# A change to a kernel

A Trainium2 kernel in raw Bass. Each change is traced through the code before it is run; then its result is given, and at the end why.

## The inputs

From the reference program:

~~~python
kernel_name = 'mk_adaln_ffn_d1_seqx_r8_55236c'
_drawn_inputs = setup_inputs
def setup_inputs(seed: int=0):
    np.random.seed(seed)
    _w = jnp.asarray
    def _rec_inputs():
        import jax
        import jax.numpy as jnp
        _rk = jax.random.key(seed)
        x = -7.109e-05 + 0.9999 * jax.random.normal(jax.random.fold_in(_rk, 1), (128, 32, 512), jnp.float32)
        _lenS = 32 - jax.random.randint(jax.random.fold_in(_rk, 7), (128,), 0, max(1, 32 // 4) + 1, jnp.int32)
        _lenS2 = 32 - jax.random.randint(jax.random.fold_in(_rk, 8), (128,), 0, max(1, 32 // 4) + 1, jnp.int32)
        itok_B_0_15 = jax.random.randint(jax.random.fold_in(_rk, 11), (128,), 0, 16, jnp.int32)
        return (x, itok_B_0_15)
    x, itok_B_0_15 = _rec_inputs()
    def _L0_cond_setup():
        import jax, jax.numpy as jnp
        import numpy as np
        B, C, T = (64, 32, 512)
        S, D = (16, 32)
        key = jax.random.key(seed)
        k1, k2, k3 = jax.random.split(key, 3)
        x = jax.random.normal(k1, (B, C, T), dtype=jnp.float32)
        condition = jax.random.randint(k2, (B,), 0, S, dtype=jnp.int64)
        bound = float(np.sqrt(6.0 / C))
        weights = jax.random.uniform(k3, (S, C, D), dtype=jnp.float32, minval=-bound, maxval=bound)
        return {'x': x, 'condition': condition, 'weights': weights}
    _L0_cond_all = _L0_cond_setup()
    _L0_cond_in = {k: v for k, v in _L0_cond_all.items() if k in ('weights',)}
    del _L0_cond_all
    def _L0_ffn_setup():
        import jax, jax.numpy as jnp
        import numpy as np
        C_CLAMP = 0.5
        EPS = 1e-06
        key = jax.random.key(seed)
        ks = jax.random.split(key, 6)
        B_, S, D, O, R, E = (4, 256, 512, 512, 16, 8)
        x = jax.random.normal(ks[0], (B_, S, D), dtype=jnp.float32)
        W = jax.random.normal(ks[1], (O, D), dtype=jnp.float32) * (1.0 / np.sqrt(D))
        b = jax.random.normal(ks[2], (O,), dtype=jnp.float32) * 0.01
        A = jax.random.normal(ks[3], (E, D, R), dtype=jnp.float32) * (1.0 / np.sqrt(D))
        Bm = jax.random.normal(ks[4], (E, R, O), dtype=jnp.float32) * (1.0 / np.sqrt(R))
        p_scores = jax.random.uniform(ks[5], (E,), dtype=jnp.float32)
        return {'x': x, 'W': W, 'b': b, 'A': A, 'B': Bm, 'p_scores': p_scores}
    _L0_ffn_all = _L0_ffn_setup()
    _L0_ffn_in = {k: v for k, v in _L0_ffn_all.items() if k in ('W', 'b', 'A', 'B', 'p_scores')}
    del _L0_ffn_all
    return {'x': x, 'itok_B_0_15': itok_B_0_15, 'L0_cond_weights': _L0_cond_in['weights'], 'L0_ffn_W': _L0_ffn_in['W'], 'L0_ffn_b': _L0_ffn_in['b'], 'L0_ffn_A': _L0_ffn_in['A'], 'L0_ffn_B': _L0_ffn_in['B'], 'L0_ffn_p_scores': _L0_ffn_in['p_scores']}
def setup_inputs(seed=0):
    import zlib
    import numpy as np
    out = dict(_drawn_inputs(seed))
    spreads = {}
    factors = {'L0_ffn_b': 8.0}
    for name, (base, spread) in spreads.items():
        noise = np.random.default_rng([zlib.crc32(name.encode()), seed]).standard_normal(out[name].shape)
        drawn = base * np.exp(spread * noise) if base else spread * noise
        out[name] = jnp.asarray(drawn.astype(out[name].dtype))
    for name, factor in factors.items():
        out[name] = (out[name] * factor).astype(out[name].dtype)
    return out
~~~

## The kernel

This version passes the check below.

~~~python
from contextlib import ExitStack
import concourse.bass as bass
from concourse import mybir
F32 = mybir.dt.float32
F32R = mybir.dt.float32r
I32 = mybir.dt.int32
ALU = mybir.AluOpType
ACT = mybir.ActivationFunctionType
P = 128
TILES = 2
CLAMP = 0.5
EPS = 1e-6
def adaln_ffn(nc, x, cond, cond_w, w_t, bias, a_t, b_lora, p_scores, out):
    batches, chan, feat = x.shape
    nbatch = P // chan
    rows = batches * chan
    steps = rows // (P * TILES)
    K = feat // P
    O = w_t.shape[1]
    R = a_t.shape[1]
    experts = p_scores.shape[0]
    assert O == feat and R == P and nbatch * chan == P and steps % 2 == 0 and steps >= 6
    x_rows = x.rearrange("b c t -> (b c) t")
    out_rows = out.rearrange("b c t -> (b c) t")
    mix_rows = cond_w.rearrange("s c d -> (s c) d")
    with ExitStack() as ctx:
        def sb(name, shape, dt=F32):
            return ctx.enter_context(nc.sbuf_tensor(name, shape, dt))
        def psum(name, shape):
            return ctx.enter_context(nc.psum_tensor(name, shape, F32))
        def sem(name):
            return ctx.enter_context(nc.semaphore(name))
        def slots(make, name, n, *a):
            return [make(f"{name}{i}", *a) for i in range(n)]
        w_raw = sb("w_raw", [P, K, O])
        w_hi = sb("w_hi", [P, K, O], F32R)
        w_lo = sb("w_lo", [P, K, O], F32R)
        a_raw = sb("a_raw", [P, K, R])
        a_hi = sb("a_hi", [P, K, R], F32R)
        a_lo = sb("a_lo", [P, K, R], F32R)
        b_raw = sb("b_raw", [P, O])
        b_scaled = sb("b_scaled", [P, O])
        b_hi = sb("b_hi", [P, O], F32R)
        b_lo = sb("b_lo", [P, O], F32R)
        p_col = sb("p_col", [P, 1])
        bias_all = sb("bias_all", [P, O])
        cond_row = sb("cond_row", [1, batches], I32)
        mix = slots(sb, "mix", 2, [P, TILES * P])
        x_sb = [slots(sb, f"x_sb{par}_", TILES, [P, feat]) for par in range(2)]
        ht_hi = sb("ht_hi", [P, K, TILES * P], F32R)
        ht_lo = sb("ht_lo", [P, K, TILES * P], F32R)
        ut_hi = sb("ut_hi", [P, TILES * P], F32R)
        ut_lo = sb("ut_lo", [P, TILES * P], F32R)
        z_sb = slots(sb, "z_sb", TILES, [P, O])
        resid = slots(sb, "resid", TILES, [P, O])
        out_sb = slots(sb, "out_sb", TILES, [P, O])
        z_squares = slots(sb, "z_squares", TILES, [P, O])
        m_squares = slots(sb, "m_squares", TILES, [P, O])
        sumsq = slots(sb, "sumsq", TILES, [P, 2])
        norms = slots(sb, "norms", TILES, [P, 2])
        gam = slots(sb, "gam", TILES, [P, 3])
        h_ps = slots(psum, "h_ps", TILES, [P, K, P])
        z_ps = slots(psum, "z_ps", TILES, [P, O])
        m_ps = slots(psum, "m_ps", TILES, [P, O])
        u_ps = psum("u_ps", [P, TILES * P])
        cond_in = sem("cond_in")
        w_in = slots(sem, "w_in", K)
        a_in = sem("a_in")
        b_in = sem("b_in")
        p_in = sem("p_in")
        bias_in = sem("bias_in")
        mix_in = slots(sem, "mix_in", 2)
        x_in = [slots(sem, f"x_in{par}_", TILES) for par in range(2)]
        stored = slots(sem, "stored", TILES)
        mix_zeroed = sem("mix_zeroed")
        w_hi_done = sem("w_hi_done")
        w_lo_done = sem("w_lo_done")
        a_hi_done = sem("a_hi_done")
        a_lo_done = sem("a_lo_done")
        b_scaled_done = sem("b_scaled_done")
        b_hi_done = sem("b_hi_done")
        b_lo_done = sem("b_lo_done")
        h_done = slots(sem, "h_done", TILES)
        ht_hi_done = slots(sem, "ht_hi_done", TILES)
        ht_lo_done = slots(sem, "ht_lo_done", TILES)
        z_done = slots(sem, "z_done", TILES)
        z_biased = slots(sem, "z_biased", TILES)
        z_squared = slots(sem, "z_squared", TILES)
        resid_done = slots(sem, "resid_done", TILES)
        u_done = sem("u_done")
        ut_hi_done = sem("ut_hi_done")
        ut_lo_done = sem("ut_lo_done")
        m_done = slots(sem, "m_done", TILES)
        m_squared = slots(sem, "m_squared", TILES)
        norms_done = slots(sem, "norms_done", TILES)
        gam_part = slots(sem, "gam_part", TILES)
        gam_clamped = slots(sem, "gam_clamped", TILES)
        out_done = slots(sem, "out_done", TILES)
        block = ctx.enter_context(nc.Block())
        def wait_freed(eng, freed, count):
            if not (isinstance(count, int) and count == 0):
                eng.wait_ge(freed, count)
        def pairs(eng, step):
            for par in range(2):
                step(par, 0, par, True, True)
            with eng.Fori(1, steps // 2 - 1) as pair:
                for par in range(2):
                    step(2 * pair + par, pair, par, True, True)
            last = steps // 2 - 1
            for par in range(2):
                step(2 * last + par, last, par, par == 0, False)
        @block.sync
        def _(sp):
            def load_x(s, par, j):
                sp.dma_start(x_sb[par][j][:, :], x_rows[bass.ds((s * TILES + j) * P, P), :])\
                    .then_inc(x_in[par][j], 16)
            def load_mix(s, par):
                for n in range(TILES * nbatch):
                    lo = n % nbatch * chan
                    which = sp.value_load(cond_row[0:1, bass.ds(s * TILES * nbatch + n, 1)],
                                          min_val=0, max_val=cond_w.shape[0] - 1)
                    sp.dma_start(mix[par][lo:lo + chan, n * chan:(n + 1) * chan],
                                 mix_rows[bass.ds(which * chan, chan), :]).then_inc(mix_in[par], 16)
            sp.dma_start(cond_row[:, :], cond.rearrange("(a b) -> a b", a=1)).then_inc(cond_in, 16)
            for j in range(TILES):
                load_x(0, 0, j)
            sp.wait_ge(cond_in, 16)
            sp.wait_ge(mix_zeroed, 2)
            load_mix(0, 0)
            for j in range(TILES):
                load_x(1, 1, j)
            load_mix(1, 1)
            def step(s, pair, par, has_next, has_after_next):
                if has_after_next:
                    sp.wait_ge(h_done[TILES - 1], s + 1)
                    load_mix(s + 2, par)
                    for j in range(TILES):
                        sp.wait_ge(resid_done[j], s + 1)
                        load_x(s + 2, par, j)
                for j in range(TILES):
                    sp.wait_ge(out_done[j], s + 1)
                    sp.dma_start(out_rows[bass.ds((s * TILES + j) * P, P), :], out_sb[j][:, :])\
                        .then_inc(stored[j], 16)
            pairs(sp, step)
            for j in range(TILES):
                sp.wait_ge(stored[j], 16 * steps)
        @block.gpsimd
        def _(pool):
            for par in range(2):
                nc.gpsimd.memset(mix[par][:, :], 0.0).then_inc(mix_zeroed, 1)
            def step(s, pair, par, has_next, has_after_next):
                for j in range(TILES):
                    pool.wait_ge(z_biased[j], s + 1)
                    wait_freed(pool, out_done[j], s)
                    pool.wait_ge(x_in[par][j], 16 * pair + 16)
                    nc.gpsimd.tensor_tensor(resid[j][:, :], z_sb[j][:, :], x_sb[par][j][:, :], ALU.add)\
                        .then_inc(resid_done[j], 1)
            pairs(pool, step)
        @block.scalar
        def _(act):
            nc.scalar.preload_act_table(ACT.Sqrt)
            act.dma_start(w_raw[:, 0, :], w_t[0:P, :]).then_inc(w_in[0], 16)
            act.dma_start(w_raw[:, 1, :], w_t[P:2 * P, :]).then_inc(w_in[1], 16)
            act.dma_start(a_raw[:, :, :], a_t.rearrange("(k p) r -> p k r", p=P)).then_inc(a_in, 16)
            for k in range(2, K):
                act.dma_start(w_raw[:, k, :], w_t[k * P:(k + 1) * P, :]).then_inc(w_in[k], 16)
            act.dma_start(b_raw[:, :], b_lora).then_inc(b_in, 16)
            with nc.allow_non_contiguous_dma(reason="one score for each partition, once"):
                act.dma_start(p_col[:, :], p_scores.rearrange("(e a) -> e a", a=1)
                              .unsqueeze(1).to_broadcast([experts, P // experts, 1])).then_inc(p_in, 16)
            act.dma_start(bias_all[:, :], bias.rearrange("(a o) -> a o", a=1).to_broadcast([P, O]))\
                .then_inc(bias_in, 16)
            def split_ht(j, s):
                act.wait_ge(h_done[j], s + 1)
                nc.scalar.copy(ht_hi[:, :, j * P:(j + 1) * P], h_ps[j][:, :, :]).then_inc(ht_hi_done[j], 1)
            for k in range(K):
                act.wait_ge(w_in[k], 16)
                nc.scalar.copy(w_hi[:, k, :], w_raw[:, k, :]).then_inc(w_hi_done, 1)
                if k == 0:
                    split_ht(0, 0)
                if k == 1:
                    split_ht(1, 0)
                if k == 2:
                    act.wait_ge(a_in, 16)
                    nc.scalar.copy(a_hi[:, :, :], a_raw[:, :, :]).then_inc(a_hi_done, 1)
            act.wait_ge(b_scaled_done, 1)
            nc.scalar.copy(b_hi[:, :], b_scaled[:, :]).then_inc(b_hi_done, 1)
            def step(s, pair, par, has_next, has_after_next):
                def square_z(j):
                    act.wait_ge(z_biased[j], s + 1)
                    wait_freed(act, out_done[j], s)
                    nc.scalar.activation(z_squares[j][:, :], z_sb[j][:, :], ACT.Square,
                                         accum_out=sumsq[j][:, 0:1]).then_inc(z_squared[j], 1)
                def square_m(j):
                    act.wait_ge(m_done[j], s + 1)
                    nc.scalar.activation(m_squares[j][:, :], m_ps[j][:, :], ACT.Square,
                                         accum_out=sumsq[j][:, 1:2]).then_inc(m_squared[j], 1)
                def norms_of(j):
                    act.wait_ge(z_squared[j], s + 1)
                    act.wait_ge(m_squared[j], s + 1)
                    nc.scalar.activation(norms[j][:, :], sumsq[j][:, :], ACT.Sqrt).then_inc(norms_done[j], 1)
                square_z(0)
                act.wait_ge(u_done, s + 1)
                nc.scalar.copy(ut_hi[:, :], u_ps[:, :]).then_inc(ut_hi_done, 1)
                if has_next:
                    split_ht(0, s + 1)
                square_z(1)
                square_m(0)
                norms_of(0)
                if has_next:
                    split_ht(1, s + 1)
                square_m(1)
                norms_of(1)
            pairs(act, step)
        @block.vector
        def _(dve):
            def split_ht(j, s):
                dve.wait_ge(ht_hi_done[j], s + 1)
                at = slice(j * P, (j + 1) * P)
                nc.vector.tensor_tensor(ht_lo[:, :, at], h_ps[j][:, :, :], ht_hi[:, :, at].bitcast(F32),
                                        ALU.subtract).then_inc(ht_lo_done[j], 1)
            for k in range(K):
                dve.wait_ge(w_hi_done, k + 1)
                nc.vector.tensor_tensor(w_lo[:, k, :], w_raw[:, k, :], w_hi[:, k, :].bitcast(F32),
                                        ALU.subtract).then_inc(w_lo_done, 1)
                if k == 0:
                    split_ht(0, 0)
                if k == 1:
                    split_ht(1, 0)
                if k == 2:
                    dve.wait_ge(a_hi_done, 1)
                    nc.vector.tensor_tensor(a_lo[:, :, :], a_raw[:, :, :], a_hi[:, :, :].bitcast(F32),
                                            ALU.subtract).then_inc(a_lo_done, 1)
            dve.wait_ge(b_in, 16)
            dve.wait_ge(p_in, 16)
            nc.vector.tensor_scalar(b_scaled[:, :], b_raw[:, :], p_col[:, 0:1], None, ALU.mult)\
                .then_inc(b_scaled_done, 1)
            dve.wait_ge(b_hi_done, 1)
            nc.vector.tensor_tensor(b_lo[:, :], b_scaled[:, :], b_hi[:, :].bitcast(F32), ALU.subtract)\
                .then_inc(b_lo_done, 1)
            dve.wait_ge(bias_in, 16)
            def step(s, pair, par, has_next, has_after_next):
                def add_bias(j):
                    dve.wait_ge(z_done[j], s + 1)
                    wait_freed(dve, z_squared[j], s)
                    wait_freed(dve, resid_done[j], s)
                    nc.vector.tensor_tensor(z_sb[j][:, :], z_ps[j][:, :], bias_all[:, :], ALU.add)\
                        .then_inc(z_biased[j], 1)
                def output(j):
                    dve.wait_ge(norms_done[j], s + 1)
                    nc.vector.tensor_scalar(gam[j][:, 0:1], norms[j][:, 1:2], EPS, None, ALU.add)\
                        .then_inc(gam_part[j], 1)
                    dve.wait_ge(gam_part[j], 3 * s + 1)
                    nc.vector.reciprocal(gam[j][:, 1:2], gam[j][:, 0:1]).then_inc(gam_part[j], 1)
                    dve.wait_ge(gam_part[j], 3 * s + 2)
                    nc.vector.scalar_tensor_tensor(out=gam[j][:, 2:3], in0=norms[j][:, 0:1], scalar=CLAMP,
                                                   in1=gam[j][:, 1:2], op0=ALU.mult, op1=ALU.mult)\
                        .then_inc(gam_part[j], 1)
                    dve.wait_ge(gam_part[j], 3 * s + 3)
                    nc.vector.tensor_scalar(gam[j][:, 0:1], gam[j][:, 2:3], 1.0, None, ALU.min)\
                        .then_inc(gam_clamped[j], 1)
                    dve.wait_ge(gam_clamped[j], s + 1)
                    dve.wait_ge(resid_done[j], s + 1)
                    wait_freed(dve, stored[j], 16 * s)
                    nc.vector.scalar_tensor_tensor(out=out_sb[j][:, :], in0=m_ps[j][:, :],
                                                   scalar=gam[j][:, 0:1], in1=resid[j][:, :],
                                                   op0=ALU.mult, op1=ALU.add).then_inc(out_done[j], 1)
                add_bias(0)
                dve.wait_ge(ut_hi_done, s + 1)
                nc.vector.tensor_tensor(ut_lo[:, :], u_ps[:, :], ut_hi[:, :].bitcast(F32), ALU.subtract)\
                    .then_inc(ut_lo_done, 1)
                if has_next:
                    split_ht(0, s + 1)
                add_bias(1)
                output(0)
                if has_next:
                    split_ht(1, s + 1)
                output(1)
            pairs(dve, step)
        @block.tensor
        def _(pe):
            def mix_channels(j, pair, par):
                pe.wait_ge(x_in[par][j], 16 * pair + 16)
                pe.wait_ge(mix_in[par], 16 * TILES * nbatch * (pair + 1))
                for k in range(K):
                    last = nc.tensor.matmul(h_ps[j][:, k, :], x_sb[par][j][:, k * P:(k + 1) * P],
                                            mix[par][:, j * P:(j + 1) * P], start=True, stop=True)
                last.then_inc(h_done[j], 1)
            for j in range(TILES):
                mix_channels(j, 0, 0)
            def step(s, pair, par, has_next, has_after_next):
                def product_z(j):
                    pe.wait_ge(ht_hi_done[j], s + 1)
                    pe.wait_ge(ht_lo_done[j], s + 1)
                    wait_freed(pe, z_biased[j], s)
                    rows_j = slice(j * P, (j + 1) * P)
                    for k in range(K):
                        pe.wait_ge(w_lo_done, k + 1)
                        nc.tensor.matmul(z_ps[j][:, :], ht_hi[:, k, rows_j], w_hi[:, k, :],
                                         start=(k == 0), stop=False)
                        nc.tensor.matmul(z_ps[j][:, :], ht_hi[:, k, rows_j], w_lo[:, k, :],
                                         start=False, stop=False)
                        last = nc.tensor.matmul(z_ps[j][:, :], ht_lo[:, k, rows_j], w_hi[:, k, :],
                                                start=False, stop=(k == K - 1))
                    last.then_inc(z_done[j], 1)
                def product_u():
                    pe.wait_ge(ht_hi_done[1], s + 1)
                    pe.wait_ge(ht_lo_done[1], s + 1)
                    pe.wait_ge(a_lo_done, 1)
                    for k in range(K):
                        nc.tensor.matmul(u_ps[:, :], a_hi[:, k, :], ht_hi[:, k, :], start=(k == 0), stop=False)
                        nc.tensor.matmul(u_ps[:, :], a_hi[:, k, :], ht_lo[:, k, :], start=False, stop=False)
                        last = nc.tensor.matmul(u_ps[:, :], a_lo[:, k, :], ht_hi[:, k, :],
                                                start=False, stop=(k == K - 1))
                    last.then_inc(u_done, 1)
                def product_m(j):
                    pe.wait_ge(ut_hi_done, s + 1)
                    pe.wait_ge(ut_lo_done, s + 1)
                    pe.wait_ge(b_lo_done, 1)
                    wait_freed(pe, out_done[j], s)
                    rows_j = slice(j * P, (j + 1) * P)
                    nc.tensor.matmul(m_ps[j][:, :], ut_hi[:, rows_j], b_hi[:, :], start=True, stop=False)
                    nc.tensor.matmul(m_ps[j][:, :], ut_hi[:, rows_j], b_lo[:, :], start=False, stop=False)
                    nc.tensor.matmul(m_ps[j][:, :], ut_lo[:, rows_j], b_hi[:, :], start=False, stop=True)\
                        .then_inc(m_done[j], 1)
                product_z(0)
                product_u()
                if has_next:
                    mix_channels(0, pair + par, 1 - par)
                product_z(1)
                product_m(0)
                if has_next:
                    mix_channels(1, pair + par, 1 - par)
                product_m(1)
            pairs(pe, step)
def kernel(x, itok_B_0_15, L0_cond_weights, L0_ffn_W, L0_ffn_b, L0_ffn_A, L0_ffn_B, L0_ffn_p_scores):
    import numpy as np
    import concourse.bacc as bacc
    from concourse.bass_utils import run_bass_kernel_spmd
    nc = bacc.Bacc("TRN2", target_bir_lowering=False, num_devices=1)
    feat = L0_ffn_W.shape[1]
    a = np.asarray(L0_ffn_A)
    b = np.asarray(L0_ffn_B)
    arrays = {
        "x": np.ascontiguousarray(x),
        "cond": np.ascontiguousarray(itok_B_0_15),
        "cond_w": np.ascontiguousarray(L0_cond_weights),
        "w_t": np.ascontiguousarray(np.asarray(L0_ffn_W).T),
        "bias": np.ascontiguousarray(L0_ffn_b),
        "a_t": np.ascontiguousarray(a.transpose(1, 0, 2).reshape(feat, -1)),
        "b_lora": np.ascontiguousarray(b.reshape(-1, b.shape[-1])),
        "p_scores": np.ascontiguousarray(L0_ffn_p_scores),
    }
    args = [nc.dram_tensor(f"in_{n}", v.shape, mybir.dt.from_np(v.dtype), kind="ExternalInput").ap()
            for n, v in arrays.items()]
    out = nc.dram_tensor("out_0", arrays["x"].shape, F32, kind="ExternalOutput").ap()
    adaln_ffn(nc, *args, out)
    r = run_bass_kernel_spmd(nc, [{f"in_{n}": v for n, v in arrays.items()}], core_ids=[0])
    return r.results[0]["out_0"]
~~~

## The check

Each version is built for the chip and then run in the instruction-level simulator with its race detector on. The run must end, and the outputs must be finite and agree with the reference within bounds. A version can fail by a data race, a semaphore race, a deadlock, NaN or inf, wrong values, a read of memory that it has not written, or a refusal by the build. The simulator fills memory that was never written with NaN and refuses most reads of bytes that still belong to an earlier tile. The race detector takes semaphore waits and drains, with what follows from them, as order. Queue order serves between TensorE's matmuls and transposes, except in the row-tile case below; on another engine it does not order a compute instruction's write after an earlier compute instruction's read, whatever the distance. It also counts as data races, when nothing orders them, two engines on one PSUM bank and 32-partition quadrant, reads included; two matmuls from different row tiles of one tiling mode into one bank and quadrant; and two Pool instructions in which different Q7 cores both read or both write the same 16 partitions, the cores being counted from each operand's start partition. A wait on an engine's compute instruction covers its earlier compute instructions. Most reads of SBUF or PSUM bytes last written under another tensor's name are refused, padding included.

## Change 1, to the kernel above

~~~diff
--- before.py
+++ after.py
@@ -14,7 +14,8 @@
     batches, chan, feat = x.shape
     nbatch = P // chan
     rows = batches * chan
-    steps = rows // (P * TILES)
+    tiles = rows // P
+    steps = tiles // TILES
     K = feat // P
     O = w_t.shape[1]
     R = a_t.shape[1]
@@ -44,8 +45,14 @@
         b_lo = sb("b_lo", [P, O], F32R)
         p_col = sb("p_col", [P, 1])
         bias_all = sb("bias_all", [P, O])
-        cond_row = sb("cond_row", [1, batches], I32)
-        mix = slots(sb, "mix", 2, [P, TILES * P])
+        cond_all = sb("cond_all", [P, tiles, nbatch], I32)
+        part_col = sb("part_col", [P, 1], I32)
+        cond_scaled = sb("cond_scaled", [P, tiles], I32)
+        mix_index = sb("mix_index", [P, tiles], I32)
+        index_now = slots(sb, "index_now", TILES, [P, 1], I32)
+        own_block = sb("own_block", [P, nbatch, chan])
+        mix_row = slots(sb, "mix_row", TILES, [P, chan])
+        mix = slots(sb, "mix", TILES, [P, nbatch, chan])
         x_sb = [slots(sb, f"x_sb{par}_", TILES, [P, feat]) for par in range(2)]
         ht_hi = sb("ht_hi", [P, K, TILES * P], F32R)
         ht_lo = sb("ht_lo", [P, K, TILES * P], F32R)
@@ -69,10 +76,14 @@
         b_in = sem("b_in")
         p_in = sem("p_in")
         bias_in = sem("bias_in")
-        mix_in = slots(sem, "mix_in", 2)
+        mix_row_in = slots(sem, "mix_row_in", TILES)
         x_in = [slots(sem, f"x_in{par}_", TILES) for par in range(2)]
         stored = slots(sem, "stored", TILES)
-        mix_zeroed = sem("mix_zeroed")
+        block_zeroed = sem("block_zeroed")
+        block_set = sem("block_set")
+        part_done = sem("part_done")
+        cond_scaled_done = sem("cond_scaled_done")
+        mix_index_done = sem("mix_index_done")
         w_hi_done = sem("w_hi_done")
         w_lo_done = sem("w_lo_done")
         a_hi_done = sem("a_hi_done")
@@ -80,6 +91,8 @@
         b_scaled_done = sem("b_scaled_done")
         b_hi_done = sem("b_hi_done")
         b_lo_done = sem("b_lo_done")
+        index_done = slots(sem, "index_done", TILES)
+        mix_done = slots(sem, "mix_done", TILES)
         h_done = slots(sem, "h_done", TILES)
         ht_hi_done = slots(sem, "ht_hi_done", TILES)
         ht_lo_done = slots(sem, "ht_lo_done", TILES)
@@ -114,26 +127,13 @@
             def load_x(s, par, j):
                 sp.dma_start(x_sb[par][j][:, :], x_rows[bass.ds((s * TILES + j) * P, P), :])\
                     .then_inc(x_in[par][j], 16)
-            def load_mix(s, par):
-                for n in range(TILES * nbatch):
-                    lo = n % nbatch * chan
-                    which = sp.value_load(cond_row[0:1, bass.ds(s * TILES * nbatch + n, 1)],
-                                          min_val=0, max_val=cond_w.shape[0] - 1)
-                    sp.dma_start(mix[par][lo:lo + chan, n * chan:(n + 1) * chan],
-                                 mix_rows[bass.ds(which * chan, chan), :]).then_inc(mix_in[par], 16)
-            sp.dma_start(cond_row[:, :], cond.rearrange("(a b) -> a b", a=1)).then_inc(cond_in, 16)
-            for j in range(TILES):
-                load_x(0, 0, j)
-            sp.wait_ge(cond_in, 16)
-            sp.wait_ge(mix_zeroed, 2)
-            load_mix(0, 0)
-            for j in range(TILES):
-                load_x(1, 1, j)
-            load_mix(1, 1)
+            sp.dma_start(cond_all[:, :, :].rearrange("p t n -> p (t n)"),
+                         cond.rearrange("(a b) -> a b", a=1).to_broadcast([P, batches])).then_inc(cond_in, 16)
+            for s in range(2):
+                for j in range(TILES):
+                    load_x(s, s, j)
             def step(s, pair, par, has_next, has_after_next):
                 if has_after_next:
-                    sp.wait_ge(h_done[TILES - 1], s + 1)
-                    load_mix(s + 2, par)
                     for j in range(TILES):
                         sp.wait_ge(resid_done[j], s + 1)
                         load_x(s + 2, par, j)
@@ -146,15 +146,54 @@
                 sp.wait_ge(stored[j], 16 * steps)
         @block.gpsimd
         def _(pool):
-            for par in range(2):
-                nc.gpsimd.memset(mix[par][:, :], 0.0).then_inc(mix_zeroed, 1)
+            nc.gpsimd.iota(part_col[:, :], pattern=[[0, 1]], base=0, channel_multiplier=1).then_inc(part_done, 1)
+            def take_index(s, j):
+                nc.gpsimd.tensor_copy(index_now[j][:, :], mix_index[:, bass.ds(s * TILES + j, 1)])\
+                    .then_inc(index_done[j], 1)
+            def gather(j):
+                nc.gpsimd.indirect_dma_start(
+                    out=mix_row[j][:, :], out_offset=None, in_=mix_rows,
+                    in_offset=bass.IndirectOffsetOnAxis(ap=index_now[j][:, 0:1], axis=0),
+                ).then_inc(mix_row_in[j], 16)
+            def spread(s, j):
+                pool.wait_ge(mix_row_in[j], 16 * s + 16)
+                wait_freed(pool, h_done[j], s)
+                nc.gpsimd.tensor_tensor(mix[j][:, :, :], own_block[:, :, :],
+                                        mix_row[j][:, :].unsqueeze(1).to_broadcast([P, nbatch, chan]),
+                                        ALU.mult).then_inc(mix_done[j], 1)
+            pool.wait_ge(mix_index_done, 1)
+            for j in range(TILES):
+                take_index(0, j)
+            for j in range(TILES):
+                pool.wait_ge(index_done[j], 1)
+                gather(j)
+            pool.wait_ge(block_set, nbatch)
+            for j in range(TILES):
+                spread(0, j)
+                take_index(1, j)
+            for j in range(TILES):
+                pool.wait_ge(mix_done[j], 1)
+                pool.wait_ge(index_done[j], 2)
+                gather(j)
             def step(s, pair, par, has_next, has_after_next):
+                for j in range(TILES):
+                    if has_next:
+                        spread(s + 1, j)
+                    if has_after_next:
+                        take_index(s + 2, j)
+                if has_after_next:
+                    for j in range(TILES):
+                        pool.wait_ge(mix_done[j], s + 2)
+                        pool.wait_ge(index_done[j], s + 3)
                 for j in range(TILES):
                     pool.wait_ge(z_biased[j], s + 1)
                     wait_freed(pool, out_done[j], s)
                     pool.wait_ge(x_in[par][j], 16 * pair + 16)
                     nc.gpsimd.tensor_tensor(resid[j][:, :], z_sb[j][:, :], x_sb[par][j][:, :], ALU.add)\
                         .then_inc(resid_done[j], 1)
+                    if has_after_next and j == 0:
+                        for i in range(TILES):
+                            gather(i)
             pairs(pool, step)
         @block.scalar
         def _(act):
@@ -219,6 +258,20 @@
                 at = slice(j * P, (j + 1) * P)
                 nc.vector.tensor_tensor(ht_lo[:, :, at], h_ps[j][:, :, :], ht_hi[:, :, at].bitcast(F32),
                                         ALU.subtract).then_inc(ht_lo_done[j], 1)
+            blocks = [slice(n * chan, (n + 1) * chan) for n in range(nbatch)]
+            nc.vector.memset(own_block[:, :, :], 0.0).then_inc(block_zeroed, 1)
+            dve.wait_ge(block_zeroed, 1)
+            for n, at in enumerate(blocks):
+                nc.vector.memset(own_block[at, n, :], 1.0).then_inc(block_set, 1)
+            dve.wait_ge(cond_in, 16)
+            for n, at in enumerate(blocks):
+                nc.vector.tensor_scalar(cond_scaled[at, :], cond_all[at, :, n], float(chan), float(-n * chan),
+                                        ALU.mult, ALU.add).then_inc(cond_scaled_done, 1)
+            dve.wait_ge(cond_scaled_done, nbatch)
+            dve.wait_ge(part_done, 1)
+            nc.vector.tensor_tensor(mix_index[:, :], cond_scaled[:, :],
+                                    part_col[:, 0:1].to_broadcast([P, tiles]), ALU.add)\
+                .then_inc(mix_index_done, 1)
             for k in range(K):
                 dve.wait_ge(w_hi_done, k + 1)
                 nc.vector.tensor_tensor(w_lo[:, k, :], w_raw[:, k, :], w_hi[:, k, :].bitcast(F32),
@@ -279,15 +332,15 @@
             pairs(dve, step)
         @block.tensor
         def _(pe):
-            def mix_channels(j, pair, par):
+            def mix_channels(j, s, pair, par):
                 pe.wait_ge(x_in[par][j], 16 * pair + 16)
-                pe.wait_ge(mix_in[par], 16 * TILES * nbatch * (pair + 1))
+                pe.wait_ge(mix_done[j], s + 1)
                 for k in range(K):
                     last = nc.tensor.matmul(h_ps[j][:, k, :], x_sb[par][j][:, k * P:(k + 1) * P],
-                                            mix[par][:, j * P:(j + 1) * P], start=True, stop=True)
+                                            mix[j][:, :, :], start=True, stop=True)
                 last.then_inc(h_done[j], 1)
             for j in range(TILES):
-                mix_channels(j, 0, 0)
+                mix_channels(j, 0, 0, 0)
             def step(s, pair, par, has_next, has_after_next):
                 def product_z(j):
                     pe.wait_ge(ht_hi_done[j], s + 1)
@@ -326,11 +379,11 @@
                 product_z(0)
                 product_u()
                 if has_next:
-                    mix_channels(0, pair + par, 1 - par)
+                    mix_channels(0, s + 1, pair + par, 1 - par)
                 product_z(1)
                 product_m(0)
                 if has_next:
-                    mix_channels(1, pair + par, 1 - par)
+                    mix_channels(1, s + 1, pair + par, 1 - par)
                 product_m(1)
             pairs(pe, step)
 def kernel(x, itok_B_0_15, L0_cond_weights, L0_ffn_W, L0_ffn_b, L0_ffn_A, L0_ffn_B, L0_ffn_p_scores):
~~~

### Trace

1. Hunks in order. `steps` becomes `tiles // TILES`. SBUF: `cond_row` and the two wide `mix` go; `cond_all`, `part_col`, `cond_scaled`, `mix_index`, `index_now`, `own_block`, `mix_row` and a per-tile `mix` come in. Semaphores: `mix_in` and `mix_zeroed` go; `mix_row_in`, `block_zeroed`, `block_set`, `part_done`, `cond_scaled_done`, `mix_index_done`, `index_done`, `mix_done` come in. SP: `load_mix` and the waits on `cond_in`, `mix_zeroed` and `h_done[TILES - 1]` go. Pool: iota, index copies, gathers and multiplies. Vector: mask and index preamble. PE: `mix_channels` gains `s`, waits `mix_done`, and reads a 3-D `mix[j]`.

2. Numbers. batches=128, chan=32, nbatch=4, rows=4096, tiles=32, steps=16, K=4. `pairs` runs s=0,1, then pair 1..6 giving s=2..13, then s=14 (`has_next` only) and s=15 (neither). The new tensors take only a few KiB per partition.

3. Are the indices right? For partitions 32n..32n+31, `cond_scaled` = 32·cond[t,n] − 32n. Adding `part_col` = p gives 32·cond + (p − 32n), which is row c of the chosen weight in `mix_rows`, shape [512, 32]. The maximum is 15·32+31 = 511, within 512 rows, and the minimum is 0. The VectorE ALU is fp32, exact below 2^24, so these integers survive. Tile column t = 2s+j has conditions 4t..4t+3, matching the `(t n)` layout of `cond_all`.

4. Is `mix` the same matrix? `own_block[at, n, :]` is 1 only for n = p//32, and `mix[j][p,n,d] = own_block · mix_row[p,d]`. Flattened, column 32n+d is nonzero only on its own 32 rows. The old code placed the same block at rows lo, columns n·chan. All 128×128 elements are written, zeros included, since 0 times a finite weight is 0. No NaN enters, because `mix_row` is filled on all 128 partitions by the gather.

5. Vector preamble. The zero memset is waited by `block_zeroed` ≥ 1 before the four one-writes, whose starts 0/32/64/96 are quadrant starts. `cond_all` is read after `cond_in` ≥ 16. `mix_index` waits `cond_scaled_done` ≥ 4 and `part_done` ≥ 1. The two-input add starts both SBUF inputs at partition 0, so the quadrant hang in the Trainium skill's VectorE page is not reached. Pool waits `mix_index_done` and `block_set` ≥ 4 before using either result.

6. Pool prologue. `take_index(0,j)` makes `index_done[j]`=1, waited before `gather(j)`. `spread(0,j)` waits `mix_row_in[j]` ≥ 16, the full count of one DMA. Can `take_index(1,j)` overwrite `index_now[j]` under the gather? No: that same 16 shows that gather has finished, and it comes first in the stream. The second gather overwrites `mix_row[j]` only after `mix_done[j]` ≥ 1, and reads `index_now[j]` after `index_done[j]` ≥ 2.

7. Pool step 0: `spread(1,j)` waits `mix_row_in[j]` ≥ 32 and `h_done[j]` ≥ 1, so PE has finished the first read of `mix[j]`. `take_index(2,j)` follows the 32. Then `mix_done[j]` ≥ 2 and `index_done[j]` ≥ 3 precede the gathers issued after the first residual. Middle, s=7: 144, `h_done` ≥ 8, column 18+j, `mix_done` ≥ 9, `index_done` ≥ 10. Last with a gather, s=13: column 30+j ≤ 31. At s=14 `spread(15,j)` waits 256, and sixteen gathers per slot were issued. At s=15 nothing remains. Every gather has its slot's semaphore alone in flight, so no partial counts mix.

8. Does an earlier Pool read need a wait that is missing? Writes to `mix[j]` follow PE's `h_done`; writes to `mix_row[j]` follow `mix_done[j]`; writes to `index_now[j]` follow the gather's completion. All Pool operands start at partition 0, so each core stays on its own partitions.

9. Removed SP wait: `h_done[TILES - 1]` ≥ s+1 went with `load_mix`, and `x_sb[par][j]` is still read by PE. `load_x(s + 2, par, j)` waits `resid_done[j]` ≥ s+1. That residual waited `z_biased[j]` ≥ s+1, which followed `z_done[j]`, which followed `ht_hi_done[j]`, which followed `h_done[j]` ≥ s+1. The matmul read is ordered by that chain.

10. PE. `mix_channels(0, s + 1, pair + par, 1 - par)` waits `mix_done[0]` ≥ s+2, exactly what `spread(s+1,0)` yields. The x counts are unchanged: for s=1, pair 0, par 1, the next is par 0 with count 32. `h_ps` reuse still rests on the `ht_lo_done` waits in `product_z` and `product_u`. The moving operand is [128,4,32], 128 contiguous fp32, against an output of 128 columns. Whether the builder compares ranks is not shown; the element counts agree.

11. Deadlock? Start: iota needs nothing, so Vector passes `part_done`; Pool then gathers, spreads, and PE mixes step 0. ACT and Vector reach their first `split_ht` afterwards. Steady state: Pool in step s needs `h_done[1]` ≥ s+1, made in PE step s−1 after `product_m(0)`. That needs `out_done[0]` ≥ s−1, from output(0) of step s−2, whose residual belongs to Pool step s−2, already issued. `mix_channels(1, s)` needs `mix_done[1]` ≥ s+1, from Pool step s−1's opening, ahead of its residuals. The gather for s+1 comes in step s−1 after a residual needing only `z_biased[0]` ≥ s and `out_done[0]` ≥ s−1. No cycle closes.

12. Operand legality. Pool's new instructions touch no PSUM: iota, copies, an fp32 multiply with a zero-step broadcast, and an indirect DMA, which the Trainium skill's DMA page assigns to GpSimd. The gather writes [128,32] without a cast. Dynamic column offsets step whole int32 elements.

13. Weighing: every new buffer has a writer before its first read and a wait before each reuse. The riskiest access is the reload of `x_sb` after losing the `h_done` wait, closed by `sp.wait_ge(resid_done[j], s + 1)` through the z chain. The rank of the matmul operand leaves a small build risk. The version is expected to pass.

Verdict before the run: it passes the check (chance of passing: 86 in 100).

### Result

The version passed the check.

## Why change 1 passed

A near version failed with a data race:

~~~text
RaceCondition: Serialization hazard (Pool instruction with Q7 core 0 writing SBUF partitions 32-47 then Pool instruction with Q7 core 2 writing SBUF partitions 32-47): the earlier instruction is Pool instruction #7 and engine Pool is only synchronized with Pool instructions through #4 when the current instruction issues; two Q7 cores both reading, or both writing, the same 16 SBUF partitions at the same time can corrupt data and hang the Pool engine (seen on trn2 hardware). Make the Pool engine wait for the earlier instruction's completion before it issues the current one.
Earlier instruction:
[cut]
~~~

From that version to this one (the hunks that bear on the fault; 3 others are left out):

~~~diff
--- before.py
+++ after.py
@@ -147,12 +147,5 @@
         @block.gpsimd
         def _(pool):
-            blocks = [slice(n * chan, (n + 1) * chan) for n in range(nbatch)]
-            for at in blocks:
-                nc.gpsimd.iota(chan_col[at, :], pattern=[[0, 1]], base=0, channel_multiplier=1)\
-                    .then_inc(chan_done, 1)
-            nc.gpsimd.memset(own_block[:, :, :], 0.0).then_inc(block_zeroed, 1)
-            pool.wait_ge(block_zeroed, 1)
-            for n, at in enumerate(blocks):
-                nc.gpsimd.memset(own_block[at, n, :], 1.0).then_inc(block_set, 1)
+            nc.gpsimd.iota(part_col[:, :], pattern=[[0, 1]], base=0, channel_multiplier=1).then_inc(part_done, 1)
             def take_index(s, j):
                 nc.gpsimd.tensor_copy(index_now[j][:, :], mix_index[:, bass.ds(s * TILES + j, 1)])\
@@ -266,16 +259,18 @@
                 nc.vector.tensor_tensor(ht_lo[:, :, at], h_ps[j][:, :, :], ht_hi[:, :, at].bitcast(F32),
                                         ALU.subtract).then_inc(ht_lo_done[j], 1)
+            blocks = [slice(n * chan, (n + 1) * chan) for n in range(nbatch)]
+            nc.vector.memset(own_block[:, :, :], 0.0).then_inc(block_zeroed, 1)
+            dve.wait_ge(block_zeroed, 1)
+            for n, at in enumerate(blocks):
+                nc.vector.memset(own_block[at, n, :], 1.0).then_inc(block_set, 1)
             dve.wait_ge(cond_in, 16)
-            dve.wait_ge(chan_done, nbatch)
-            for n in range(nbatch):
-                at = slice(n * chan, (n + 1) * chan)
-                nc.vector.tensor_scalar(cond_scaled[at, :], cond_all[at, :, n], float(chan), None, ALU.mult)\
-                    .then_inc(cond_scaled_done, 1)
-            for n in range(nbatch):
-                at = slice(n * chan, (n + 1) * chan)
-                dve.wait_ge(cond_scaled_done, n + 1)
-                nc.vector.tensor_tensor(mix_index[at, :], cond_scaled[at, :],
-                                        chan_col[at, 0:1].to_broadcast([chan, tiles]), ALU.add)\
-                    .then_inc(mix_index_done, 1)
+            for n, at in enumerate(blocks):
+                nc.vector.tensor_scalar(cond_scaled[at, :], cond_all[at, :, n], float(chan), float(-n * chan),
+                                        ALU.mult, ALU.add).then_inc(cond_scaled_done, 1)
+            dve.wait_ge(cond_scaled_done, nbatch)
+            dve.wait_ge(part_done, 1)
+            nc.vector.tensor_tensor(mix_index[:, :], cond_scaled[:, :],
+                                    part_col[:, 0:1].to_broadcast([P, tiles]), ALU.add)\
+                .then_inc(mix_index_done, 1)
             for k in range(K):
                 dve.wait_ge(w_hi_done, k + 1)
~~~

The easiest place to break was the setup that needs different values on each 32-partition block: the mask and the row indices.

The near version did the mask, and the `chan_col` iota, on Pool in slices. An operand starting at partition 32 puts core 0 on 32-47; a full one puts core 2 there. The message names that order, core 0 then core 2. The first such pair in program order is `nc.gpsimd.iota(chan_col[at, :]` for the second block, then `nc.gpsimd.memset(own_block[:, :, :], 0.0)`, with no wait between. They write different tensors; sharing the 16 partitions is enough.

The deciding rule is the message's: two cores both writing the same 16 partitions need a wait on the earlier instruction. The Trainium skill's GPSIMD engine page supports it: consecutive Pool instructions are no barrier between cores.

The passing version keeps one Pool instruction there, `nc.gpsimd.iota(part_col[:, :]`, starting at partition 0. Both memsets of `own_block` move to VectorE. `float(-n * chan)` removes each block's offset, so the full iota gives the same indices. Every remaining Pool compute operand covers all partitions from 0, so no two cores share a group.

The trace in hindsight. The forecast was right. Step 8 decided it: "All Pool operands start at partition 0, so each core stays on its own partitions". Step 13 named the `x_sb` reload as riskiest, and its chain through `resid_done` holds; the near run failed at the Pool cores instead. Step 11's "needing only" is too narrow: that residual also waits on `x_in[par][j]`, which closes no cycle because the load waits on a residual two steps earlier. The pass settles step 10's open doubt: the builder took `mix[j][:, :, :]` as the moving operand against a 128-column output. A run on a chip is not run.

To carry over. When per-block setup is placed on Pool, compare the start partitions of the operands of any two Pool instructions with no wait on the earlier one between them, even across different tensors, since a slice starting at 32 and a full operand put different cores on the same 16 partitions.
